# A change to a kernel

A Trainium2 kernel in raw Bass. Each change is traced through the code before it is run; then its result is given, and at the end why.

## The inputs

From the reference program:

~~~python
kernel_name = 'mk_xattn_ffn_d2_seqx_r4_f7cc3b'
~~~

The reference program's inputs, by name, type and shape:

~~~text
x: float32 [4, 512, 256]
ctx_1024: float32 [4, 512, 256]
mask_1x1xSxS_fk0: float32 [1, 1, 512, 512]
mask_Bx1x1xS_ff1: float32 [4, 1, 1, 512]
L0_xattn_wq1: float32 [256, 256]
L0_xattn_bq1: float32 [256]
L0_xattn_wk1: float32 [256, 256]
L0_xattn_bk1: float32 [256]
L0_xattn_wv1: float32 [256, 256]
L0_xattn_bv1: float32 [256]
L0_xattn_wo1: float32 [256, 256]
L0_xattn_bo1: float32 [256]
L0_xattn_wq2: float32 [256, 256]
L0_xattn_bq2: float32 [256]
L0_xattn_wk2: float32 [256, 256]
L0_xattn_bk2: float32 [256]
L0_xattn_wv2: float32 [256, 256]
L0_xattn_bv2: float32 [256]
L0_xattn_wo2: float32 [256, 256]
L0_xattn_bo2: float32 [256]
L0_xattn_w_ff1: float32 [256, 1024]
L0_xattn_b_ff1: float32 [1024]
L0_xattn_w_ff2: float32 [1024, 256]
L0_xattn_b_ff2: float32 [256]
L0_xattn_g1: float32 [256]
L0_xattn_be1: float32 [256]
L0_xattn_g2: float32 [256]
L0_xattn_be2: float32 [256]
L0_xattn_g3: float32 [256]
L0_xattn_be3: float32 [256]
L0_ffn_weight_q: int8 [256, 256]
L0_ffn_weight_scale: float32 [256]
L0_ffn_bias: float32 [256]
L1_xattn_wq_w: float32 [256, 256]
L1_xattn_wq_b: float32 [256]
L1_xattn_wk_w: float32 [256, 256]
L1_xattn_wk_b: float32 [256]
L1_xattn_wv_w: float32 [256, 256]
L1_xattn_wv_b: float32 [256]
L1_xattn_dense_w: float32 [256, 256]
L1_xattn_dense_b: float32 [256]
L1_ffn_router_w: float32 [16, 256]
L1_ffn_gate_up_w: float32 [16, 256, 512]
L1_ffn_down_w: float32 [16, 256, 256]
L1_ffn_shared_gate_w: float32 [512, 256]
L1_ffn_shared_up_w: float32 [512, 256]
L1_ffn_shared_down_w: float32 [256, 512]
~~~

## The kernel

This version passes the check below. Parts that the changes do not touch are left out, as marked.

~~~python
import itertools
from contextlib import ExitStack
import concourse.bass as bass
from concourse import mybir
ALU = mybir.AluOpType
ACT = mybir.ActivationFunctionType
AX = mybir.AxisListType
F32 = mybir.dt.float32
BF16 = mybir.dt.bfloat16
I8 = mybir.dt.int8
I32 = mybir.dt.int32
U32 = mybir.dt.uint32
B, S, D, H = 4, 512, 256, 16
DEPTH = D // H
P = 128
QT = S // P
# ... lines 17 to 19 left out
NE, EH = 16, 256
SH = 512
# ... lines 22 to 36 left out
HT = SH // P
TOPK = 2
TILES = 2 * B * S // P + NE - 1
# ... lines 40 to 301 left out
def build(nc, x, ctxT, am, amT, pmrow, pmcol, wqkv, wo, bqk, brow, bff1, wff1, wff2, wi8,
# ... lines 303 to 320 left out
    with ExitStack() as phase:
# ... lines 322 to 346 left out
        before = sb("before", [P, P], BF16)
        R = [acc[:, p * QT:(p + 1) * QT, :] for p in range(B)]
# ... lines 349 to 358 left out
        hid = [ff_h[:, HT * p:HT * (p + 1), :] for p in range(EARLY_SHARED)]
# ... lines 360 to 447 left out
        EARLY, LATE = 2 * 16, 4 * 16
# ... lines 449 to 453 left out
        with nc.Block() as block:
# ... lines 455 to 588 left out
            def _(pool):
# ... lines 590 to 637 left out
                def norm(p, t):
                    pool.wait_ge(hn_ready[p], 4)
                    if (p, t) == (0, 0):
                        pool.wait_ge(late_in, LATE)
# ... lines 642 to 669 left out
                def affine(p, i, half):
                    if (p, i) == (0, 1):
                        pool.wait_ge(late_in, LATE)
                    pool.wait_ge(hn_ready[p], i + 1)
                    rows = R[p][:, 2 * half:2 * half + 2, :]
                    for op, row_of in ((ALU.mult, GAIN), (ALU.add, BETA)):
                        ins = pool.tensor_tensor(rows, rows, b_row[:, row_of + i - 1, :].unsqueeze(1)
# ... lines 677 to 681 left out
                def residual(p, i, half):
# ... lines 683 to 689 left out
                    rows = R[p][:, 2 * half:2 * half + 2, :]
                    ins = pool.tensor_tensor(rows, rows, b_row[:, row_of, :].unsqueeze(1)
# ... lines 692 to 722 left out
            def _(act):
# ... lines 724 to 772 left out
                for kind, *at in ORDER:
# ... lines 774 to 798 left out
                    elif kind == "swish":
                        p, m = at
                        i = p * HT + m
                        if i >= 2:
                            read_done(act, ("up", (i - 2) // HT, (i - 2) % HT))
# ... lines 804 to 810 left out
            def _(pe):
# ... lines 812 to 925 left out
                for kind, *at in ORDER:
# ... lines 927 to 943 left out
                    elif kind == "col":
                        n, what, m, kd = at
                        if n == B:
                            pe.wait_ge(late_in, LATE)
# ... lines 948 to 952 left out
                    elif kind == "out":
                        n, half, i = at
                        if n == 0 and half == 0:
                            pe.wait_ge(late_in, LATE)
# ... lines 957 to 972 left out
                    elif kind == "down":
                        read_done(pe, ("up", p, HT - 1))
                        tokens(("down", *at[0:2]), at[1], hid[p], s_dn, HT, (at[2],))
# ... lines 976 to 1004 left out
            def _(dve):
# ... lines 1006 to 1016 left out
                def statistics(p, i, half):
# ... lines 1018 to 1020 left out
                    if i == 4:
                        dve.wait_ge(norm_ready, QT * p + 2 * half + 2)
                        dve.wait_ge(again_in[p], 16)
                        rows = slice(2 * half, 2 * half + 2)
                        link(dve.tensor_tensor(R[p][:, rows, :], R[p][:, rows, :], T[p][:, rows, :], ALU.add))
# ... lines 1026 to 1134 left out
                def hidden(p, m):
                    i = p * HT + m
# ... lines 1137 to 1139 left out
                for kind, *at in ORDER:
# ... lines 1141 to 1169 left out
                        add("out", n, R[p], (R if a == 2 else T)[p], at[1])
                    elif kind == "ffadd":
                        dve.wait_ge(res_ready[p], RES[2])
                        add("ff2", p, R[p], T[p], at[1])
                    elif kind == "hid":
                        hidden(*at)
                    elif kind == "sadd":
                        dve.wait_ge(hn_ready[p], NORMS)
                        add("down", p, R[p], R[p], at[1])
                    elif kind == "i8turned":
                        m = bank_of(("i8T", p))
                        left(dve.tensor_copy(xqT[p].rearrange("p k s -> p (k s)"), m[:, :].bitcast(BF16)),
                             ("i8T", p))
                    elif kind == "i8add":
                        half = at[1]
                        m = bank_of(("i8", p, half))
                        for i in range(2):
                            t = 2 * half + i
                            ins = dve.scalar_tensor_tensor(out=T[p][:, t, :], in0=m[:, i * D:(i + 1) * D],
                                                           scalar=xscale[p][:, t:t + 1], in1=b_row[:, I8S, :],
                                                           op0=ALU.mult, op1=ALU.mult)
                        left(ins, ("i8", p, half))
                        read_done(dve, ("i8", p, half))
                        dve.wait_ge(res_ready[p], RES[4])
                        rows = slice(2 * half, 2 * half + 2)
                        link(dve.tensor_tensor(R[p][:, rows, :], T[p][:, rows, :], R[p][:, rows, :], ALU.add))
                    elif kind == "top":
                        m = bank_of(("logits", p))
                        left(dve.tensor_copy(lg[:, :, :].rearrange("p t e -> p (t e)"), m[:, 0:QT * NE]),
                             ("logits", p))
                        read_done(dve, ("logits", p))
                        if p:
                            dve.wait_ge(gate_sem[p - 1], 1)
                        else:
                            dve.wait_ge(consts_pool, 9)
                        for t in range(QT):
                            ins = dve.max(top[:, t, :], lg[:, t, :])
                        ins.then_inc(top_ready[p], 1)
                        dve.wait_ge(top_ready[p], 1)
                        for t in range(QT):
                            ins = dve.max_index(topi[:, t, :], top[:, t, :], lg[:, t, :])
                        link(ins)
                        link(dve.tensor_copy(route[p][:, :, 0:2], topi[:, :, 0:2]))
                        for t in range(QT):
                            for k in range(2):
                                ins = dve.tensor_scalar(sel[p % 2][:, k, t, :], iota_e[:, :], route[p][:, t, k:k + 1],
                                                        None, ALU.is_equal)
                        link(ins)
                        dve.tensor_tensor(both[p % 2][:, :, :], sel[p % 2][:, 0, :, :], sel[p % 2][:, 1, :, :],
                                          ALU.add).then_inc(both_ready[p], 1)
                    elif kind == "route":
                        dve.wait_ge(gate_sem[p], 1)
                        link(dve.tensor_scalar(gate_e[p][:, :, :], gate_e[p][:, :, :], 1.0, None, ALU.add))
                        dve.reciprocal(tags[:, p * QT:(p + 1) * QT, :, 1], gate_e[p][:, :, :])
                        m = bank_of(("rank", p))[:, 0:(QT + 1) * NE].rearrange("p (t e) -> p t e", e=NE)
                        link(dve.tensor_tensor(ranks[:, :, :], m[:, 0:QT, :],
                                               cnt[:, :].unsqueeze(1).broadcast_to([P, QT, NE]), ALU.add))
                        ins = dve.tensor_tensor(cnt[:, :], m[:, QT, :], cnt[:, :], ALU.add)
                        left(ins, ("rank", p))
                        read_done(dve, ("rank", p))
                        link(dve.tensor_tensor(sel[p % 2][:, :, :, :], sel[p % 2][:, :, :, :],
                                               ranks[:, :, :].unsqueeze(1).broadcast_to([P, 2, QT, NE]), ALU.mult))
                        link(dve.tensor_reduce(route[p][:, :, 2:4].rearrange("p t k -> p k t"), sel[p % 2][:, :, :, :],
                                               AX.X, ALU.add))
                        link(dve.scalar_tensor_tensor(out=slotf[:, :, :], in0=route[p][:, :, 0:2], scalar=float(SLOTS),
                                                      in1=route[p][:, :, 2:4], op0=ALU.mult, op1=ALU.add))
                        if p == 0:
                            dve.wait_ge(consts_pool, 11)
                        dve.tensor_copy(slot[:, p * QT:(p + 1) * QT, :], slotf[:, :, :]).then_inc(route_ready[p], 1)
    experts(nc, cnt, identf, acc, tags, slot, hT_last, s_gu, s_dn, swish, tagged, t_scr, tag_scr,
            gate_up, down, out)
def experts(nc, cnt, identf, acc, tags, slot, hT_last, s_gu, s_dn, sg, tagged, t_scr, tag_scr,
            gate_up, down, out):
    with ExitStack() as phase:
        def sb(name, shape, dt):
            return phase.enter_context(nc.sbuf_tensor(name, shape, dt))
        def sem(name):
            return phase.enter_context(nc.semaphore(name))
        NX = 33
        ROWS_SEM = 8
# ... lines 1250 to 1255 stand in the diff
        hid = sb("hid2", [P, 2, HT, S], F32)
        w_now = hid[:, 1, :, :].rearrange("p (i k) n -> p i k n", i=2)
        iota_t = sb("iota_t", [1, TILES], F32)
        iota_p = sb("iota_p", [P, 1], F32)
        ones_e = sb("ones_e", [P, NE], F32)
        ntile = sb("ntile", [P, NE], F32)
        end = sb("end", [P, NE], F32)
        past = sb("past", [1, TILES, NE], F32)
        texp = sb("texp", [1, TILES], F32)
        gone = sb("gone", [P, NE], F32)
        gone_tiles = sb("gone_tiles", [P, NE], F32)
        which = sb("which", [P, 1], F32)
        before_it = sb("before_it", [P, 1], F32)
        table_row = sb("table_row", [P, 1], U32)
        table = sb("table", [TILES, P, 2], F32)
        tag = sb("tag", [P, TILES], F32)
        gate = sb("gate", [P, TILES], F32)
        first_of = sb("first_of", [1, TILES], F32)
        landed = sb("landed", [1, TILES + 2], F32)
        landings = sb("landings", [1, TILES], I32)
        home = sb("home", [P, TILES], U32)
        token = sb("token", [P, TILES], U32)
        xr = sb("xr", [P, NX, D], F32)
        spare = [h.rearrange("p k (a n) -> p (k a) n", n=D) for h in hT_last[0:2]]
        spare.append(s_gu.rearrange("p i k (a n) -> p (i k a) n", n=D))
        homes = [xr[:, i, :] for i in range(NX)] + [h[:, i, :] for h in spare for i in range(h.shape[1])]
        homes_free = NX * [0] + 4 * [HT] + 4 * [2 * HT] + 8 * [3 * HT]
        xT = sb("xT", [P, 3, KD, P], F32)
        sgt = sb("sgt", [P, 2, EH], F32)
        ht = sb("ht", [P, 2, EH // P, P], F32)
        yt = sb("yt", [P, NY, D], F32)
        bank = [phase.enter_context(nc.psum_tensor(f"ebank{i}", [P, 512], F32)) for i in range(8)]
        w_in = sem("w_in")
        consts = sem("consts")
        row_ready = sem("row_ready")
        table_in = sem("table_in")
        table_turned = sem("table_turned")
        token_ready = sem("token_ready")
        up_full = sem("up_full")
        sg_done = sem("sg_done")
        hid_done = sem("hid_done")
        y_full = sem("y_full")
        y_read = sem("y_read")
        chain2 = sem("chain2")
        xr_in = [sem(f"xr_in{i}") for i in range(ROWS_SEM)]
        xT_full = sem("xT_full")
        xT_read = sem("xT_read")
        gu_full = sem("gu_full")
        staged = sem("staged")
        sg_ready = sem("sg_ready")
        h_ready = sem("h_ready")
        yt_full = sem("yt_full")
        yt_read = sem("yt_read")
        sum_out = [sem(f"sum_out{i}") for i in range(NY)]
        rows_out = sem("rows_out")
        landings_ready = sem("landings_ready")
        apart = sem("apart")
        tokens_of = t_scr.rearrange("b s n -> (b s) n")
        table_of = tag_scr.rearrange("(r q) c -> r (q c)", q=P)
        sums = out.rearrange("b s n -> (b s) n")
        def rows_landed(s):
            if s < NY:
                return sum_out[s], 16
            return xr_in[(s - NY) % ROWS_SEM], 16 * ((s - NY) // ROWS_SEM + 1)
        with nc.Block() as block:
            @block.sync
            def _(sp):
                sp.wait_ge(table_in, 16)
                for n in range(NE):
                    sp.dma_start(w_gu[:, n, :, :], gate_up[n].rearrange("(k p) n -> p k n", p=P)).then_inc(w_in, 16)
                    sp.dma_start(w_dn[:, n, :, :], down[n].rearrange("(k p) n -> p k n", p=P)).then_inc(w_in, 16)
                o = out.rearrange("b (t p) n -> b p t n", p=P)
                for b in range(B):
                    if b >= EARLY_SHARED:
                        sp.wait_ge(y_read, (b - EARLY_SHARED + 1) * QT)
                    sp.dma_start(o[b], acc[:, b * QT:(b + 1) * QT, :]).then_inc(rows_out, 16)
                sp.wait_ge(landings_ready, 1)
                for s in range(1, TILES):
                    sp.wait_ge(sum_out[(s - 1) % NY],
                               sp.value_load(landings[0:1, s:s + 1], min_val=16, max_val=8 * TILES))
                    sp.sem_inc(apart, 1)
                for i in range(NY):
                    sp.wait_ge(sum_out[i], 16 + 16 * ((TILES + NY - 1 - i) // NY))
            @block.gpsimd
            def _(pool):
                pool.iota(iota_t[:, :], [[1, TILES]], base=0, channel_multiplier=0,
                          allow_small_or_imprecise_dtypes=True).then_inc(consts, 1)
                pool.iota(iota_p[:, :], [[0, 1]], base=0, channel_multiplier=1,
                          allow_small_or_imprecise_dtypes=True).then_inc(consts, 1)
                pool.memset(table[:, :, :], NOWHERE).then_inc(consts, 1)
                pool.iota(landed[0:1, 1:TILES + 2], [[16, (TILES + 1) // NY], [0, NY]], base=16, channel_multiplier=0,
                          allow_small_or_imprecise_dtypes=True).then_inc(consts, 1)
                pool.wait_ge(consts, 4)
                pool.wait_ge(row_ready, 1)
                pool.wait_ge(tagged, 32 * TT)
                pool.indirect_dma_start(table[:, :, :].rearrange("s p c -> s (p c)"), None, table_of,
                                        bass.IndirectOffsetOnAxis(table_row[0:TILES, 0:1], 0),
                                        bounds_check=NE * SLOTS // P - 1, oob_is_err=False).then_inc(table_in, 16)
                pool.wait_ge(token_ready, 1)
                def rows(s):
                    landed_on, count = rows_landed(s)
                    if count > 16:
                        pool.wait_ge(landed_on, count - 16)
                    if homes_free[s]:
# ... lines 1360 to 1366 stand in the diff
                    if s:
                        pool.wait_ge(apart, s)
                    pool.wait_ge(yt_read, s + 1)
# ... lines 1370 to 1375 stand in the diff
                    act.wait_ge(up_full, n + 1)
                    if n >= 2:
                        act.wait_ge(hid_done, n - 1)
                    act.activation(sg[:, n % 2, :], bank[(n % 2) * 2][:, :], ACT.Silu).then_inc(sg_done, 1)
                def stage(s):
                    e = act.value_load(tile_expert[0:1, s:s + 1], min_val=0, max_val=NE - 1)
                    act.activation(w_now[:, s % 2, :, :].rearrange("p k n -> p (k n)"),
                                   w_gu[:, bass.ds(e, 1), :, :].rearrange("p a k n -> p (a k n)"),
                                   ACT.Identity).then_inc(staged, 1)
                act.wait_ge(w_in, 32 * NE)
                act.wait_ge(y_full, (LATE - 1) * QT)
                stage(0)
                stage(1)
                for s in range(TILES + 1):
                    if s < TILES:
                        act.wait_ge(gu_full, s + 1)
                        if s >= 2:
                            act.wait_ge(h_ready, s - 1)
                        act.activation(sgt[:, s % 2, :], bank[2 + s % 2][:, 0:EH], ACT.Silu).then_inc(sg_ready, 1)
                    if s + 2 < TILES:
                        stage(s + 2)
                    if s >= 1:
                        n = s - 1
                        act.wait_ge(yt_full, n + 1)
                        if n >= NY:
                            act.wait_ge(sum_out[n % NY], 16 + 16 * (n // NY))
                        act.activation(yt[:, n % NY, :], bank[4 + n % 4][:, 0:D], ACT.Identity,
                                       scale=gate[:, n:n + 1]).then_inc(yt_read, 1)
            @block.tensor
            def _(pe):
                def down_products(c):
                    pe.wait_ge(hid_done, HT * (c + 1))
                    for t in range(QT):
                        n = c * QT + t
                        if n >= 4:
                            pe.wait_ge(y_read, n - 3)
                        if n == QT - 1:
                            pe.wait_ge(token_ready, 1)
                        for k in range(HT):
                            ins = pe.matmul(bank[4 + n % 4][:, 0:D], hid[:, c % 2, k, t * P:(t + 1) * P],
                                            s_dn[:, k, :], start=(k == 0), stop=(k == HT - 1))
                        ins.then_inc(y_full, 1)
                def turn_table():
                    pe.wait_ge(table_in, 16)
                    for i in range(2):
                        ins = pe.transpose(bank[7][:, i * TILES:(i + 1) * TILES], table[:, :, i],
                                           identf[0:TILES, 0:TILES])
                    ins.then_inc(table_turned, 1)
                for c in range(LATE):
                    for m in range(HT):
                        n = c * HT + m
                        if n >= 2:
                            pe.wait_ge(hid_done, n - 1)
                        for i in range(2):
                            for k in range(KD):
                                ins = pe.matmul(bank[(n % 2) * 2 + i][:, :], s_gu[:, i, k, m * P:(m + 1) * P],
                                                hT_last[c][:, k, :], start=(k == 0), stop=(k == KD - 1))
                        ins.then_inc(up_full, 1)
                        if c and m == 0:
                            down_products(c - 1)
                        if (c, m) == TURNED_AT:
                            turn_table()
                def turn_rows(s):
                    pe.wait_ge(*rows_landed(s))
                    if s >= 2:
                        pe.wait_ge(xT_read, s - 1)
                    for k in range(KD):
                        ins = pe.transpose(bank[s % 2][:, k * P:(k + 1) * P], homes[s][:, k * P:(k + 1) * P],
                                           identf[:, :])
                    ins.then_inc(xT_full, 1)
                def gate_up_product(s):
                    pe.wait_ge(xT_read, s + 1)
                    pe.wait_ge(staged, s + 1)
                    if s >= 2:
                        pe.wait_ge(h_ready, s - 1)
                    for m in range(2 * EH // P):
                        for k in range(KD):
                            ins = pe.matmul(bank[2 + s % 2][:, m * P:(m + 1) * P],
                                            w_now[:, s % 2, k, m * P:(m + 1) * P],
                                            xT[:, s % 3, k, :], start=(k == 0), stop=(k == KD - 1))
# ... lines 1456 to 1465 left out
                pe.wait_ge(hid_done, LATE * HT - 1)
                turn_rows(0)
                turn_rows(1)
                down_products(LATE - 1)
                pe.wait_ge(w_in, 32 * NE)
                expert = []
                for s in range(TILES + 1):
                    if s < TILES:
                        expert.append(pe.value_load(tile_expert[0:1, s:s + 1], min_val=0, max_val=NE - 1))
                        gate_up_product(s)
                    if s + 2 < TILES:
                        turn_rows(s + 2)
                    if s == 1:
                        pe.wait_ge(y_read, LATE * QT)
# ... lines 1480 to 1482 left out
            def _(dve):
# ... lines 1484 to 1502 left out
                def tile_experts():
                    link(dve.tensor_tensor(past[:, :, :], iota_t[0:1, :].unsqueeze(2).broadcast_to([1, TILES, NE]),
                                           end[0:1, :].unsqueeze(1).broadcast_to([1, TILES, NE]), ALU.is_ge))
# ... lines 1506 to 1509 left out
                    link(dve.tensor_tensor(first_of[:, 1:TILES], texp[:, 1:TILES], texp[:, 0:TILES - 1], ALU.not_equal))
                    link(dve.scalar_tensor_tensor(out=first_of[:, 1:TILES], in0=first_of[:, 1:TILES], scalar=16.0,
                                                  in1=landed[:, 1:TILES], op0=ALU.mult, op1=ALU.add))
                    dve.tensor_copy(landings[:, 1:TILES], first_of[:, 1:TILES]).then_inc(landings_ready, 1)
                def addresses():
                    dve.wait_ge(table_turned, 1)
                    dve.tensor_copy(gate[:, :], bank[7][:, TILES:2 * TILES])
                    link(dve.tensor_copy(tag[:, :], bank[7][:, 0:TILES]))
                    dve.tensor_copy(home[:, :], tag[:, :])
                    dve.tensor_scalar(token[:, :], tag[:, :], SLOTS - 1.0, None, ALU.min).then_inc(token_ready, 1)
                def add_shared(c):
                    for t in range(QT):
# ... lines 1522 to 1524 left out
                        dve.tensor_tensor(acc[:, r, :], bank[4 + n % 4][:, 0:D], acc[:, r, :], ALU.add)\
                            .then_inc(y_read, 1)
                places()
                for c in range(LATE):
                    for m in range(HT):
                        n = c * HT + m
                        dve.wait_ge(sg_done, n + 1)
# ... lines 1532 to 1547 left out
                add_shared(LATE - 1)
                for s in range(TILES):
# ... lines 1550 to 1554 left out
                    if s + 2 < TILES:
# ... lines 1556 to 1590 left out
~~~

## The check

Each version is built for the chip and then run in the instruction-level simulator with its race detector on. The run must end, and the outputs must be finite and agree with the reference within bounds. A version can fail by a data race, a semaphore race, a deadlock, NaN or inf, wrong values, a read of memory that it has not written, or a refusal by the build. The simulator fills memory that was never written with NaN and refuses most reads of bytes that still belong to an earlier tile.

## Change 1, to the kernel above

~~~diff
--- before.py
+++ after.py
@@ -1250,6 +1250,7 @@
         NY = 4
         LATE = B - EARLY_SHARED
         TURNED_AT = (0, 2)
+        AHEAD = 34
         w_gu = sb("w_gu", [P, NE, KD, 2 * EH], F32)
         w_dn = sb("w_dn", [P, NE, EH // P, D], F32)
         tile_expert = sb("tile_expert", [1, TILES], I32)
@@ -1360,7 +1361,12 @@
                         pool.wait_ge(up_full, homes_free[s])
                     pool.indirect_dma_start(homes[s], None, tokens_of,
                                             bass.IndirectOffsetOnAxis(token[:, s:s + 1], 0)).then_inc(landed_on, 16)
-                for s in range(TILES):
+                for s in range(AHEAD):
+                    c, i = divmod(max(s - ROWS_SEM, 0), QT + 2 * (HT - 1))
+                    if s >= ROWS_SEM and i < QT:
+                        pool.wait_ge(y_read, c * QT + i + 1)
+                    elif i >= QT and i % 2 == 0 and c < LATE - 1:
+                        pool.wait_ge(sg_done, (c + 1) * HT + 2 + (i - QT) // 2)
                     rows(s)
                 pool.wait_ge(rows_out, 16 * B)
                 for s in range(TILES):
@@ -1370,6 +1376,8 @@
                     pool.indirect_dma_start(sums, bass.IndirectOffsetOnAxis(home[:, s:s + 1], 0),
                                             yt[:, s % NY, :], None, bounds_check=SLOTS - 1, oob_is_err=False,
                                             compute_op=ALU.add).then_inc(sum_out[s % NY], 16)
+                    if s % 2 == 0 and AHEAD + s // 2 < TILES:
+                        rows(AHEAD + s // 2)
             @block.scalar
             def _(act):
                 for n in range(LATE * HT):
~~~

### Trace

1. The diff, in order.
- `AHEAD = 34` is a new Python constant in `experts`.
- The first gather loop runs `range(AHEAD)` instead of `range(TILES)`. From s = 8 it adds Pool waits on `y_read` or `sg_done` before `rows(s)`. It touches `homes`, `token`, `sum_out[0:4]`, `xr_in[0:8]` and, at row 33, `up_full`.
- The scatter loop gains `rows(AHEAD + s // 2)` after even scatters. It touches homes 34 and up, `xr_in` and `up_full`.

2. Constants. TILES = 2\*4\*512/128 + 15 = 47, QT = 4 and HT = 4. `homes` has 33 + 4 + 4 + 8 = 49 entries, and `homes_free` has 33 + 4 + 4 + 8 = 49. EARLY_SHARED is defined in a part left out. The last `homes_free` value, 3\*HT = 12, guards `s_gu`, which is read by all LATE\*HT up products, so LATE = 3. The waits below are checked with that.

3. New waits, period 4 + 6 = 10. For s = 0..7 the max gives (c, i) = (0, 0) and neither branch fires.
- s = 8..11: `y_read` 1..4.
- s = 12, 14, 16: `sg_done` 6, 7, 8.
- s = 18..21: `y_read` 5..8.
- s = 22, 24, 26: `sg_done` 10, 11, 12.
- s = 28..31: `y_read` 9..12.
- s = 32, 33: c = 2, so `c < LATE - 1` is false and there is no wait.

The totals are `y_read` = LATE\*QT = 12 and `sg_done` = LATE\*HT = 12. No threshold exceeds its total.

4. Can a producer of those counts need a gather that Pool has not issued? `sg_done` comes from ACT, gated by `up_full` and `hid_done`, neither of which needs a row gather. `y_read` 1..8 follows `down_products(0)` and `down_products(1)`. At n = 3 the PE waits `token_ready`, which Pool itself awaited before any row. `y_read` 9..12 follows `down_products(2)`, issued after `turn_rows(0)` and `turn_rows(1)`. Those wait on `sum_out[0]` and `sum_out[1]` at 16, from rows 0 and 1, which have no new wait. The printed DVE order puts `add_shared(LATE - 1)` before its tile loop, so it needs no later row. The calls of `add_shared` for c < 2 are left out, but PE's `pe.wait_ge(y_read, n - 3)` reaches 8 at n = 11, before any gather beyond rows 0 and 1 is needed. No cycle is shown.

5. Does ACT or SP close a cycle? ACT's tile part starts after `y_full` 8. SP stores `o[b]` after `y_read` 4, 8 and 12, and Pool awaits `rows_out` 64 only after its first 34 rows. Neither needs more gathers. This closes.

6. Deferred rows. Even s gives s = 0 → row 34, s = 2 → 35, s = 12 → 40, s = 24 → 46, s = 26 → 47, which fails `< TILES`. So 34..46 are each issued once, with no gap or duplicate.

7. Is each issued before PE needs it? Row r follows scatter 2(r - 34), which needs `yt_read` = 2(r - 34) + 1, given by ACT at trip 2(r - 34) + 1. PE needs row r in `turn_rows(r)` at trip r - 2. For r = 34 that is ACT trip 1 against PE trip 32. For r = 40 it is 13 against 38, and for r = 46 it is 25 against 44. ACT's trip 25 waits `gu_full` 26, which PE reaches with rows up to 27 or so, all in the first batch. The scatter's `apart` wait depends, through SP, on earlier scatters, on rows 0..3, on `y_read` and on `landings_ready`. `yt` reuse waits on `sum_out` for scatter n - 4, before which at most row 34 + (n - 4)//2 is interposed. No deadlock.

8. Could a deferred gather stall inside `rows`? Row 34: `xr_in[6]`, count 16\*(30//8 + 1) = 64, waits 48, reached by row 26. Row 42: same semaphore, count 80, waits 64, reached by row 34. Row 46: `xr_in[2]`, count 96, waits 80, reached by row 38. `up_full` 4, 8 and 12 were met before the shared phase ended. None stalls forever.

9. Semaphore race? The Trainium skill's DMA page warns that two DMAs in flight on one semaphore can fill each other's counts. `rows` still waits `count - 16` before each reuse, so each `xr_in` has one gather in flight. `sum_out[0:4]` takes only rows 0..3, which landed before scatter 0: `yt_read` 1 follows PE's tile 0, and scatter s follows PE's turn of row s. Deferred rows use only `xr_in`. `y_read` and `sg_done` keep one producing engine each.

10. Data hazards of moved gathers. Homes 33..36 alias `hT_last[0]`, 37..40 `hT_last[1]`, 41..48 `s_gu`. Their up-product readers end at `up_full` 4, 8 and 12, and `if homes_free[s]: pool.wait_ge(up_full, homes_free[s])` stays. Gathers read `tokens_of`, while scatters write `sums`, another DRAM tensor, from `yt`. `token` is fully written at `token_ready`. Each home is used once, and PE waits `rows_landed(s)` before reading it. Scatter-to-scatter order still rests on unchanged `apart` and `landings`; no gather increments a semaphore that `apart` tests in that loop.

11. Builder rules. The Pool waits are plain; the moved indirect DMA has the same operands and stays on Pool, where the skill puts indirect DMAs. No memory is added.

12. Weighing. The riskiest access is row 34 and later, written into spare homes from inside the scatter loop. `up_full` with `homes_free` closes the overwrite, and `pe.wait_ge(*rows_landed(s))` closes the read. The riskiest wait, `y_read` 12 at s = 31, needs only rows 0 and 1. The remaining doubt is in left-out DVE lines. The forecast is a pass.

Verdict before the run: it passes the check (chance of passing: 90 in 100).

### Result

The version passed the check. It also gave the right result on a Trainium2 chip.

## Why change 1 passed

A near version deadlocked:

~~~text
DeadlockException: Deadlock detected!
simulate(): machine quiescent with 6 timeline(s) still parked — deadlock:
  Core 0: PL is stuck at I-14981 (EventSemaphore, just before kernel.py:1362): sg_done (Sem212) is 12 and must be >= 14. Everything found on this core that adds to it has run; ACT I-15325 (Activation, kernel.py:1387) is the last in program order.
  Core 0: DVE is stuck at I-18483 (EventSemaphore, just before kernel.py:1561): sg_ready (Sem229) is 6 and must be >= 7. ACT I-15485 (Activation, kernel.py:1402) would add 1, but comes 2 instructions after I-15482, where ACT is stuck; 40 more instructions would add to it.
[cut]
~~~

From that version to this one:

~~~diff
--- before.py
+++ after.py
@@ -1366,5 +1366,5 @@
                     if s >= ROWS_SEM and i < QT:
                         pool.wait_ge(y_read, c * QT + i + 1)
-                    elif i >= QT and i % 2 == 0:
+                    elif i >= QT and i % 2 == 0 and c < LATE - 1:
                         pool.wait_ge(sg_done, (c + 1) * HT + 2 + (i - QT) // 2)
                     rows(s)
~~~

The easiest place to break is the new pacing before `rows(s)`. Pool may wait only for counts that the shared phase really reaches. `sg_done` is raised once per `n in range(LATE * HT)`. The message's 12, with nothing left to add to it, matches LATE = 3 and HT = 4. The formula `(c + 1) * HT + 2 + (i - QT) // 2` gives 6, 7, 8 for c = 0 and 10, 11, 12 for c = 1. At s = 32, c = 2 and i = 4, so it would give 14. The guard `c < LATE - 1` skips that wait. The largest `y_read` threshold is 12 at s = 31, equal to LATE\*QT.

The near version lacks only that guard. Its message shows Pool (PL) parked because `sg_done` is 12 and must be >= 14, which is that wait. Pool then never reaches the scatters. ACT likely stops at `act.wait_ge(sum_out[n % NY], ...)` for n = 4, after six gate activations, which fits `sg_ready` at 6 with DVE waiting for 7. ACT's own line is cut.

The rule comes from the code's counts, and the message confirms it. Rows 34 to 46 are issued long before `turn_rows` needs them, behind the kept `up_full` and `xr_in` waits.

The trace in hindsight. The forecast was right. Step 3 decided it: it listed every threshold and saw the guard drop s = 32. Step 2's LATE = 3 was inferred from `homes_free`; the message's final `sg_done` of 12 supports it. Step 9 says rows 0..3 "landed before scatter 0", which holds for row 3 too. `yt_read` 1 needs `yt_full` 1 from `down_product(0)`, which PE issues after `turn_rows(3)`. Its other clause holds as well: scatter 3 needs `yt_read` 4, hence `gu_full` 5, after `turn_rows(3)`. Steps 4 and 7 rested partly on left-out DVE and PE lines. The simulator pass settles the deadlock doubt there, and the chip run gave the right result.

To carry over. When a queue gets new pacing waits computed by `divmod` from a loop index, evaluate the threshold in the last, partial period and compare it with the total its producer ever adds. Then check that the producer needs nothing the waiting queue has yet to issue.
